# Split-float32r products for the first attention's scores and values, PE warm-up matmuls, and a regrouped fold with new PE, ACT and DVE step orders

A Trainium2 kernel in raw Bass, reviewed for correctness before it was run.

## The reference

~~~python
import numpy as np
import jax
import jax.numpy as jnp
def _softmax(x, axis=-1):
    return jax.nn.softmax(x, axis=axis)
def _gelu(x):
    return jax.nn.gelu(x, approximate=True)
def _silu(x):
    return jax.nn.silu(x)
def _sigmoid(x):
    return jax.nn.sigmoid(x)
def _layernorm(x, axis=-1, eps=1e-05):
    m = jnp.mean(x, axis=axis, keepdims=True)
    v = jnp.var(x, axis=axis, keepdims=True)
    return (x - m) / jnp.sqrt(v + eps)
def _scatter_add(tgt, idx, src, axis=0):
    return tgt.at[idx].add(src)
def _segment_sum(src, seg, n):
    return jax.ops.segment_sum(src, seg, n)
kernel_name = 'mk_conv_seq_d2_conv_nhwc512_r4_f7cdb4'
def setup_inputs(seed: int=0):
    np.random.seed(seed)
    _w = jnp.asarray
    def _rec_inputs():
        import jax
        import jax.numpy as jnp
        _gk = jax.random.key(seed)
        x = 7.22e-05 + 1 * jax.random.normal(jax.random.fold_in(_gk, 1), (4, 16, 16, 128), jnp.float32)
        return x
    x = _rec_inputs()
    def _L0_conv_setup():
        import jax, jax.numpy as jnp
        import numpy as np
        B, H, W, C = (4, 16, 16, 128)
        EPS = 0.001
        key = jax.random.key(seed)
        ks = jax.random.split(key, 16)
        c8, c2 = (C // 8, C // 2)
        sc = lambda fan_in: 1.0 / np.sqrt(fan_in)
        inp = {'x': jax.random.normal(ks[0], (B, H, W, C), dtype=jnp.float32), 'wf': jax.random.normal(ks[1], (C, c8), dtype=jnp.float32) * sc(C), 'bf': jnp.zeros((c8,), jnp.float32), 'wg': jax.random.normal(ks[2], (C, c8), dtype=jnp.float32) * sc(C), 'bg': jnp.zeros((c8,), jnp.float32), 'wh': jax.random.normal(ks[3], (C, c2), dtype=jnp.float32) * sc(C), 'bh': jnp.zeros((c2,), jnp.float32), 'wo': jax.random.normal(ks[4], (c2, C), dtype=jnp.float32) * sc(c2), 'bo': jnp.zeros((C,), jnp.float32), 'gamma': jax.random.normal(ks[5], (1,), dtype=jnp.float32) * 0.05, 'wc': jax.random.normal(ks[6], (2 * C, C), dtype=jnp.float32) * sc(2 * C), 'bc': jnp.zeros((C,), jnp.float32), 'bn_scale': jnp.ones((C,), jnp.float32), 'bn_bias': jnp.zeros((C,), jnp.float32), 'bn_mean': jnp.zeros((C,), jnp.float32), 'bn_var': jnp.ones((C,), jnp.float32)}
        return inp
    _L0_conv_all = _L0_conv_setup()
    _L0_conv_in = {k: v for k, v in _L0_conv_all.items() if k in ('wf', 'bf', 'wg', 'bg', 'wh', 'bh', 'wo', 'bo', 'gamma', 'wc', 'bc', 'bn_scale', 'bn_bias', 'bn_mean', 'bn_var')}
    del _L0_conv_all
    def _L1_conv_setup():
        import jax, jax.numpy as jnp
        import numpy as np
        B, H, W, C = (4, 16, 16, 128)
        LN_EPS = 0.001
        key = jax.random.key(seed)
        ks = jax.random.split(key, 10)
        s = 1.0 / np.sqrt(C)
        return {'x': jax.random.normal(ks[0], (B, H, W, C), dtype=jnp.float32), 'ln_g': jnp.ones((C,), jnp.float32), 'ln_b': jnp.zeros((C,), jnp.float32), 'Wq': jax.random.normal(ks[1], (C, C), jnp.float32) * s, 'bq': jnp.zeros((C,), jnp.float32), 'Wk': jax.random.normal(ks[2], (C, C), jnp.float32) * s, 'bk': jnp.zeros((C,), jnp.float32), 'Wv': jax.random.normal(ks[3], (C, C), jnp.float32) * s, 'bv': jnp.zeros((C,), jnp.float32), 'Wp': jax.random.normal(ks[4], (C, C), jnp.float32) * s, 'bp': jnp.zeros((C,), jnp.float32)}
    _L1_conv_all = _L1_conv_setup()
    _L1_conv_in = {k: v for k, v in _L1_conv_all.items() if k in ('ln_g', 'ln_b', 'Wq', 'bq', 'Wk', 'bk', 'Wv', 'bv', 'Wp', 'bp')}
    del _L1_conv_all
    return {'x': x, 'L0_conv_wf': _L0_conv_in['wf'], 'L0_conv_bf': _L0_conv_in['bf'], 'L0_conv_wg': _L0_conv_in['wg'], 'L0_conv_bg': _L0_conv_in['bg'], 'L0_conv_wh': _L0_conv_in['wh'], 'L0_conv_bh': _L0_conv_in['bh'], 'L0_conv_wo': _L0_conv_in['wo'], 'L0_conv_bo': _L0_conv_in['bo'], 'L0_conv_gamma': _L0_conv_in['gamma'], 'L0_conv_wc': _L0_conv_in['wc'], 'L0_conv_bc': _L0_conv_in['bc'], 'L0_conv_bn_scale': _L0_conv_in['bn_scale'], 'L0_conv_bn_bias': _L0_conv_in['bn_bias'], 'L0_conv_bn_mean': _L0_conv_in['bn_mean'], 'L0_conv_bn_var': _L0_conv_in['bn_var'], 'L1_conv_ln_g': _L1_conv_in['ln_g'], 'L1_conv_ln_b': _L1_conv_in['ln_b'], 'L1_conv_Wq': _L1_conv_in['Wq'], 'L1_conv_bq': _L1_conv_in['bq'], 'L1_conv_Wk': _L1_conv_in['Wk'], 'L1_conv_bk': _L1_conv_in['bk'], 'L1_conv_Wv': _L1_conv_in['Wv'], 'L1_conv_bv': _L1_conv_in['bv'], 'L1_conv_Wp': _L1_conv_in['Wp'], 'L1_conv_bp': _L1_conv_in['bp']}
def reference(x, L0_conv_wf, L0_conv_bf, L0_conv_wg, L0_conv_bg, L0_conv_wh, L0_conv_bh, L0_conv_wo, L0_conv_bo, L0_conv_gamma, L0_conv_wc, L0_conv_bc, L0_conv_bn_scale, L0_conv_bn_bias, L0_conv_bn_mean, L0_conv_bn_var, L1_conv_ln_g, L1_conv_ln_b, L1_conv_Wq, L1_conv_bq, L1_conv_Wk, L1_conv_bk, L1_conv_Wv, L1_conv_bv, L1_conv_Wp, L1_conv_bp):
    import jax
    import jax.numpy as jnp
    def _L0_conv_ref(x, wf, bf, wg, bg, wh, bh, wo, bo, gamma, wc, bc, bn_scale, bn_bias, bn_mean, bn_var):
        import jax, jax.numpy as jnp
        import numpy as np
        B, H, W, C = (4, 16, 16, 128)
        EPS = 0.001
        b, h, w, c = x.shape
        n = h * w
        xf = x.reshape(b, n, c)
        f = xf @ wf + bf
        g = xf @ wg + bg
        hv = xf @ wh + bh
        s = jnp.einsum('bnd,bmd->bnm', g, f)
        beta = jax.nn.softmax(s, axis=-1)
        o = jnp.einsum('bnm,bmd->bnd', beta, hv)
        o = o @ wo + bo
        att = gamma * o + xf
        cat = jnp.concatenate([att, xf], axis=-1)
        y = cat @ wc + bc
        y = (y - bn_mean) * (bn_scale / jnp.sqrt(bn_var + EPS)) + bn_bias
        y = jax.nn.relu(y)
        return y.reshape(b, h, w, c)
    def _L1_conv_ref(x, ln_g, ln_b, Wq, bq, Wk, bk, Wv, bv, Wp, bp):
        import jax, jax.numpy as jnp
        import numpy as np
        B, H, W, C = (4, 16, 16, 128)
        LN_EPS = 0.001
        b, h_, w_, c = x.shape
        n = h_ * w_
        mu = jnp.mean(x, axis=-1, keepdims=True)
        var = jnp.var(x, axis=-1, keepdims=True)
        hn = (x - mu) * jax.lax.rsqrt(var + LN_EPS) * ln_g + ln_b
        hf = hn.reshape(b, n, c)
        q = hf @ Wq + bq
        k = hf @ Wk + bk
        v = hf @ Wv + bv
        scale = 1.0 / jnp.sqrt(jnp.asarray(c, x.dtype))
        scores = jnp.einsum('bqc,bkc->bqk', q, k) * scale
        attn = jax.nn.softmax(scores, axis=-1)
        o = jnp.einsum('bqk,bkc->bqc', attn, v)
        o = o @ Wp + bp
        return x + o.reshape(b, h_, w_, c)
    def _gn(v, G=32, eps=1e-05):
        B_, H_, W_, C_ = v.shape
        g = v.reshape(B_, H_, W_, G, C_ // G)
        m = jnp.mean(g, axis=(1, 2, 4), keepdims=True)
        s = jnp.var(g, axis=(1, 2, 4), keepdims=True)
        return ((g - m) / jnp.sqrt(s + eps)).reshape(v.shape)
    def _ln_c(v, eps=1e-06):
        m = jnp.mean(v, axis=-1, keepdims=True)
        s = jnp.var(v, axis=-1, keepdims=True)
        return (v - m) / jnp.sqrt(s + eps)
    def _ln_t(v, eps=1e-05):
        m = jnp.mean(v, axis=-1, keepdims=True)
        s = jnp.var(v, axis=-1, keepdims=True)
        return (v - m) / jnp.sqrt(s + eps)
    def _to_tokens(v):
        B_, H_, W_, C_ = v.shape
        return v.reshape(B_, H_ * W_, C_)
    def _from_tokens(t, like):
        return t.reshape(like.shape)
    x = _L0_conv_ref(x, L0_conv_wf, L0_conv_bf, L0_conv_wg, L0_conv_bg, L0_conv_wh, L0_conv_bh, L0_conv_wo, L0_conv_bo, L0_conv_gamma, L0_conv_wc, L0_conv_bc, L0_conv_bn_scale, L0_conv_bn_bias, L0_conv_bn_mean, L0_conv_bn_var)
    x = _L1_conv_ref(x, L1_conv_ln_g, L1_conv_ln_b, L1_conv_Wq, L1_conv_bq, L1_conv_Wk, L1_conv_bk, L1_conv_Wv, L1_conv_bv, L1_conv_Wp, L1_conv_bp)
    return x
_drawn_inputs = setup_inputs
def setup_inputs(seed=0):
    import zlib
    import numpy as np
    out = dict(_drawn_inputs(seed))
    spreads = {'L0_conv_bf': (0.0, 2.0),
     'L0_conv_bg': (0.0, 0.8),
     'L0_conv_bh': (0.0, 0.8),
     'L0_conv_bo': (0.0, 2.0),
     'L0_conv_bc': (0.0, 0.1),
     'L0_conv_bn_scale': (1.0, 0.2),
     'L0_conv_bn_bias': (0.0, 0.1),
     'L0_conv_bn_mean': (0.0, 0.1),
     'L0_conv_bn_var': (1.0, 0.2),
     'L1_conv_ln_g': (1.0, 0.2),
     'L1_conv_ln_b': (0.0, 0.1),
     'L1_conv_bq': (0.0, 0.431),
     'L1_conv_bk': (0.0, 2.0),
     'L1_conv_bv': (0.0, 0.1),
     'L1_conv_bp': (0.0, 0.1)}
    factors = {'L0_conv_wf': 4.028, 'L0_conv_wg': 4.104, 'L0_conv_wh': 3.891, 'L0_conv_wo': 3.969}
    for name, (base, spread) in spreads.items():
        noise = np.random.default_rng([zlib.crc32(name.encode()), seed]).standard_normal(out[name].shape)
        drawn = base * np.exp(spread * noise) if base else spread * noise
        out[name] = jnp.asarray(drawn.astype(out[name].dtype))
    for name, factor in factors.items():
        out[name] = (out[name] * factor).astype(out[name].dtype)
    return out
~~~

## The kernel before

This version passed the check below.

~~~python
from contextlib import ExitStack
import concourse.bass as bass
from concourse import mybir
F32 = mybir.dt.float32
ALU = mybir.AluOpType
ACT = mybir.ActivationFunctionType
AX_X = mybir.AxisListType.X
P = 128
IMAGES = 4
TOKENS = 256
TILES = TOKENS // P
C = 128
CK = C // 8
CV = C // 2
BLOCK = 32
VW = C + 2
ATTENTIONS = 2 * IMAGES
BN_EPS = 1e-3
LN_EPS = 1e-3
SCORE_SCALE = float(C) ** -0.5
X0, FG_W, COLS = 0, IMAGES * TOKENS, IMAGES * TOKENS + 2 * BLOCK
COL_NAMES = ["bf", "bg", "gamma", "bo", "ln_g", "ln_b", "bq", "bk", "bv", "bp",
             "bn_var", "bn_scale", "bc", "bn_mean", "bn_bias"]
FIRST_W = COLS + len(COL_NAMES)
FOLD0 = ["wo", "wh_t", "bh", "wc_top", "wc_top_t", "wc_bottom_t", "identity"]
FOLD0_W = (len(FOLD0) - 1) * C + 1
FOLD1 = ["wv_t", "wp", "wq", "wk"]
PE_ORDER = """FG0 FOLD0 X0 S0 S1 X1 FOLD1 T0 X2 S2 M0 T1 X3 S3 M1 T2 H0 M2 T3 Q0 H1 V4 M3 S4 Q1 H2
              V5 T4 S5 Q2 H3 V6 M4 T5 S6 Q3 V7 M5 T6 S7 M6 T7 M7""".split()
ACT_ORDER = """FG0 FOLD0 V0 E0 E1 V1 FOLD1 P0 V2 E2 P1 V3 E3 P2 P3 Q0 V4 E4 Q1
               V5 P4 E5 Q2 V6 P5 E6 Q3 V7 P6 E7 P7""".split()
DVE_ORDER = """FG0 FOLD0 N0 N1 FOLD1 P0 N2 O0 P1 N3 O1 P2 L0 O2 P3 L1 H0 K0 O3 N4 L2 H1 K1
               P4 N5 L3 H2 K2 O4 P5 N6 H3 K3 O5 P6 N7 O6 P7 O7""".split()
def attention_blocks(nc, first, fold0, fold1, out):
    with ExitStack() as ctx:
        def sb(name, shape):
            return ctx.enter_context(nc.sbuf_tensor(name, shape, F32))
        def bank(name):
            return ctx.enter_context(nc.psum_tensor(name, [P, 512], F32))
        def sem(name):
            return ctx.enter_context(nc.semaphore(name))
        first_sb = sb("first_sb", [P, FIRST_W])
        fold0_sb = sb("fold0_sb", [P, FOLD0_W])
        fold1_sb = sb("fold1_sb", [P, len(FOLD1) * C])
        minus_half = sb("minus_half", [P, TILES])
        var_eps = sb("var_eps", [P, 1])
        power = sb("power", [P, 1])
        bn_a = sb("bn_a", [P, 1])
        gamma_a = sb("gamma_a", [P, 1])
        centre = sb("centre", [P, 1])
        shift = sb("shift", [P, 1])
        both_t = sb("both_t", [P, C])
        wh_wo_t = sb("wh_wo_t", [P, C + 1])
        w1_t = sb("w1_t", [P, C])
        w2_t = sb("w2_t", [P, C])
        const0_col = sb("const0_col", [P, 1])
        w1w2 = sb("w1w2", [P, 2 * C])
        const0 = sb("const0", [P, TILES, C])
        wvp = sb("wvp", [P, C])
        const1 = sb("const1", [P, TILES, C])
        f_all = sb("f_all", [P, TOKENS])
        g_all = sb("g_all", [P, TOKENS])
        values = sb("values", [P, ATTENTIONS, TILES, 2, VW])
        xw2 = sb("xw2", [P, IMAGES, TILES, C])
        neg_max = sb("neg_max", [P, ATTENTIONS, TILES])
        probs = sb("probs", [P, ATTENTIONS, TILES, TOKENS])
        probs_t = sb("probs_t", [P, ATTENTIONS, TILES, TOKENS])
        inv_sum = sb("inv_sum", [P, ATTENTIONS, TILES])
        pre = sb("pre", [P, IMAGES, TILES, C])
        y = sb("y", [P, IMAGES, TILES, C])
        y_const = sb("y_const", [P, IMAGES, TILES, C])
        stats = sb("stats", [P, IMAGES, TILES, 6])
        mean_var = sb("mean_var", [P, IMAGES, TILES, 2])
        ln_var = sb("ln_var", [P, IMAGES, TILES])
        rstd = sb("rstd", [P, IMAGES, TILES])
        normed = sb("normed", [P, IMAGES, TILES, C])
        h_t = sb("h_t", [P, IMAGES, TOKENS])
        q_t = sb("q_t", [P, IMAGES, TOKENS])
        bq_s = sb("bq_s", [P, 1])
        k_t = sb("k_t", [P, IMAGES, TOKENS])
        result = sb("result", [P, IMAGES, TILES, C])
        score_bank = [bank(f"score_bank{i}") for i in range(2)]
        turn_bank = [bank(f"turn_bank{t}") for t in range(TILES)]
        mix_bank = bank("mix_bank")
        value_bank = bank("value_bank")
        q_bank = bank("q_bank")
        k_bank = bank("k_bank")
        x_t = first_sb[:, X0:X0 + IMAGES * TOKENS]
        wf2 = first_sb[:, FG_W:FG_W + BLOCK]
        wg2 = first_sb[:, FG_W + BLOCK:FG_W + 2 * BLOCK]
        col = {n: first_sb[:, COLS + i:COLS + i + 1] for i, n in enumerate(COL_NAMES)}
        w, at = {}, 0
        for n in FOLD0:
            w[n] = fold0_sb[:, at:at + (1 if n == "bh" else C)]
            at += 1 if n == "bh" else C
        for i, n in enumerate(FOLD1):
            w[n] = fold1_sb[:, i * C:(i + 1) * C]
        wh_t_bh = fold0_sb[0:CV, C:2 * C + 1]
        identity = w["identity"]
        first_in, fold0_in, fold1_in = (sem(n) for n in ("first_in", "fold0_in", "fold1_in"))
        half_set = sem("half_set")
        ones_set = sem("ones_set")
        fg_made = sem("fg_made")
        f_ready = sem("f_ready")
        g_ready = sem("g_ready")
        bq_scaled = sem("bq_scaled")
        eps_added = sem("eps_added")
        powered = sem("powered")
        a_ready = sem("a_ready")
        gamma_a_ready = sem("gamma_a_ready")
        centred = sem("centred")
        shift_ready = sem("shift_ready")
        both_added = sem("both_added")
        wh_wo_made = sem("wh_wo_made")
        wh_wo_ready = sem("wh_wo_ready")
        w1_t_made = sem("w1_t_made")
        w1_t_ready = sem("w1_t_ready")
        w2_t_ready = sem("w2_t_ready")
        const0_col_ready = sem("const0_col_ready")
        w1w2_made = sem("w1w2_made")
        w1w2_ready = sem("w1w2_ready")
        const0_made = sem("const0_made")
        const0_ready = sem("const0_ready")
        wvp_made = sem("wvp_made")
        wvp_ready = sem("wvp_ready")
        const1_made = sem("const1_made")
        const1_ready = sem("const1_ready")
        scores_made = sem("scores_made")
        max_ready = sem("max_ready")
        probs_ready = sem("probs_ready")
        turned = sem("turned")
        turned0_ready = sem("turned0_ready")
        turned1_ready = sem("turned1_ready")
        xv_made = sem("xv_made")
        values_ready = sem("values_ready")
        xw2_ready = sem("xw2_ready")
        mixed = sem("mixed")
        inv_ready = sem("inv_ready")
        mix_read = sem("mix_read")
        relu_ready = sem("relu_ready")
        y_const_ready = sem("y_const_ready")
        stats_ready = sem("stats_ready")
        mean_ready = sem("mean_ready")
        ln_eps_added = sem("ln_eps_added")
        rstd_ready = sem("rstd_ready")
        normed_ready = sem("normed_ready")
        h_turned = sem("h_turned")
        h_ready = sem("h_ready")
        qk_made = sem("qk_made")
        q_ready = sem("q_ready")
        k_ready = sem("k_ready")
        stored = sem("stored")
        block = ctx.enter_context(nc.Block())
        @block.sync
        def _(sp):
            sp.dma_start(first_sb[:], first).then_inc(first_in, 16)
            sp.dma_start(fold1_sb[:], fold1).then_inc(fold1_in, 16)
            for b in range(IMAGES):
                sp.wait_ge(mix_read, TILES * (IMAGES + b + 1))
                sp.dma_start(out[b].rearrange("(t p) c -> p t c", p=P), result[:, b]).then_inc(stored, 16)
            sp.wait_ge(stored, 16 * IMAGES)
        def scores_of(j, t):
            return score_bank[j % 2][:, t * TOKENS:(t + 1) * TOKENS]
        @block.gpsimd
        def _(pool):
            pool.memset(minus_half[:], -0.5).then_inc(half_set, 1)
            pool.memset(values[:, :, :, 0, C:VW], 1.0).then_inc(ones_set, 1)
            pool.wait_ge(half_set, 1)
            pool.wait_ge(eps_added, 1)
            pool.tensor_tensor(out=power[:], in0=var_eps[:], in1=minus_half[:, 0:1], op=ALU.pow).then_inc(powered, 1)
            for b in range(IMAGES):
                if b == 0:
                    pool.wait_ge(const0_ready, TILES)
                pool.wait_ge(values_ready, b + 1)
                pool.tensor_tensor(out=xw2[:, b], in0=values[:, b, :, 1, 0:C], in1=const0[:], op=ALU.add).then_inc(xw2_ready, 1)
            for b in range(IMAGES):
                pool.wait_ge(ln_eps_added, b + 1)
                pool.tensor_tensor(out=rstd[:, b], in0=ln_var[:, b], in1=minus_half[:, 0:TILES],
                                   op=ALU.pow).then_inc(rstd_ready, 1)
                if b == 0:
                    pool.wait_ge(const1_ready, TILES)
                pool.wait_ge(relu_ready, b + 1)
                pool.tensor_tensor(out=y_const[:, b], in0=y[:, b], in1=const1[:], op=ALU.add).then_inc(y_const_ready, 1)
        @block.scalar
        def _(act):
            act.dma_start(fold0_sb[:], fold0).then_inc(fold0_in, 16)
            def take_g(_):
                act.wait_ge(first_in, 16)
                act.wait_ge(fg_made, 2)
                act.activation(g_all[:], k_bank[:, 0:TOKENS], ACT.Identity,
                               bias=col["bg"]).then_inc(g_ready, 1)
            def take_folds(n):
                if n == 0:
                    act.wait_ge(wh_wo_made, 1)
                    act.activation(wh_wo_t[:], mix_bank[:, 0:C + 1], ACT.Copy).then_inc(wh_wo_ready, 1)
                    act.wait_ge(w1w2_made, 1)
                    act.activation(w1w2[:], mix_bank[:, 0:2 * C], ACT.Copy).then_inc(w1w2_ready, 1)
                else:
                    act.wait_ge(wvp_made, 1)
                    act.activation(wvp[:], turn_bank[1][:, 0:C], ACT.Copy).then_inc(wvp_ready, 1)
            def exponentials(j):
                act.wait_ge(scores_made, TILES * (j + 1))
                act.wait_ge(max_ready, j + 1)
                for t in range(TILES):
                    act.activation(probs[:, j, t], scores_of(j, t), ACT.Exp,
                                   bias=neg_max[:, j, t:t + 1]).then_inc(probs_ready, 1)
            def take_values(j):
                act.wait_ge(xv_made, j + 1)
                act.wait_ge(ones_set, 1)
                kinds = 2 if j < IMAGES else 1
                made = value_bank[:, 0:TILES * kinds * C].rearrange("p (t k n) -> p t k n", t=TILES, k=kinds)
                act.activation(values[:, j, :, 0:kinds, 0:C], made, ACT.Copy).then_inc(values_ready, 1)
            def take_turned(j):
                act.wait_ge(turned, TILES * (j + 1))
                act.activation(probs_t[:, j, 1], turn_bank[1][:, 0:TOKENS], ACT.Copy).then_inc(turned1_ready, 1)
            def take_q(b):
                act.wait_ge(qk_made, 2 * b + 1)
                act.wait_ge(bq_scaled, 1)
                act.activation(q_t[:, b], q_bank[:, 0:TOKENS], ACT.Identity, bias=bq_s[:],
                               scale=SCORE_SCALE).then_inc(q_ready, 1)
            steps = {"FG": take_g, "FOLD": take_folds, "E": exponentials, "V": take_values,
                     "P": take_turned, "Q": take_q}
            for step in ACT_ORDER:
                steps[step[:-1]](int(step[-1]))
        @block.vector
        def _(dve):
            def take_f(_):
                dve.wait_ge(first_in, 16)
                dve.wait_ge(fg_made, 1)
                dve.tensor_scalar(f_all[:], q_bank[:, 0:TOKENS], col["bf"], None, ALU.add).then_inc(f_ready, 1)
                dve.tensor_scalar(bq_s[:], col["bq"], SCORE_SCALE, None, ALU.mult).then_inc(bq_scaled, 1)
            def folds(n):
                if n == 0:
                    dve.wait_ge(first_in, 16)
                    dve.tensor_scalar(var_eps[:], col["bn_var"], BN_EPS, None, ALU.add).then_inc(eps_added, 1)
                    dve.tensor_tensor(out=centre[:], in0=col["bc"], in1=col["bn_mean"], op=ALU.subtract).then_inc(centred, 1)
                    dve.wait_ge(fold0_in, 16)
                    dve.tensor_tensor(out=both_t[:], in0=w["wc_top_t"], in1=w["wc_bottom_t"],
                                      op=ALU.add).then_inc(both_added, 1)
                    dve.wait_ge(powered, 1)
                    dve.tensor_tensor(out=bn_a[:], in0=power[:], in1=col["bn_scale"], op=ALU.mult).then_inc(a_ready, 1)
                    dve.wait_ge(a_ready, 1)
                    dve.tensor_tensor(out=gamma_a[:], in0=bn_a[:], in1=col["gamma"], op=ALU.mult).then_inc(gamma_a_ready, 1)
                    dve.wait_ge(centred, 1)
                    dve.scalar_tensor_tensor(out=shift[:], in0=centre[:], scalar=bn_a[:], in1=col["bn_bias"],
                                             op0=ALU.mult, op1=ALU.add).then_inc(shift_ready, 1)
                    dve.wait_ge(both_added, 1)
                    dve.tensor_scalar(w2_t[:], both_t[:], bn_a[:], None, ALU.mult).then_inc(w2_t_ready, 1)
                    dve.wait_ge(gamma_a_ready, 1)
                    dve.wait_ge(w1_t_made, 1)
                    dve.tensor_scalar(w1_t[:], value_bank[:, 0:C], gamma_a[:], None, ALU.mult).then_inc(w1_t_ready, 1)
                    dve.wait_ge(shift_ready, 1)
                    dve.scalar_tensor_tensor(out=const0_col[:], in0=value_bank[:, C:C + 1], scalar=gamma_a[:],
                                             in1=shift[:], op0=ALU.mult, op1=ALU.add).then_inc(const0_col_ready, 1)
                    dve.wait_ge(const0_made, 1)
                    for t in range(TILES):
                        dve.tensor_copy(const0[:, t], turn_bank[0][:, 0:C]).then_inc(const0_ready, 1)
                else:
                    dve.wait_ge(const1_made, 1)
                    for t in range(TILES):
                        dve.tensor_copy(const1[:, t], mix_bank[:, 0:C]).then_inc(const1_ready, 1)
            def maxima(j):
                dve.wait_ge(scores_made, TILES * (j + 1))
                dve.tensor_reduce(neg_max[:, j], score_bank[j % 2][:].rearrange("p (t m) -> p t m", t=TILES),
                                  AX_X, ALU.max, negate=True).then_inc(max_ready, 1)
            def take_turned(j):
                dve.wait_ge(turned, TILES * j + 1)
                dve.tensor_copy(probs_t[:, j, 0], turn_bank[0][:, 0:TOKENS]).then_inc(turned0_ready, 1)
            def take_mixed(j):
                b, last = j % IMAGES, j >= IMAGES
                dve.wait_ge(mixed, j + 1)
                made = mix_bank[:, 0:TILES * VW].rearrange("p (t n) -> p t n", t=TILES)
                dve.reciprocal(inv_sum[:, j], made[:, :, C]).then_inc(inv_ready, 1)
                dve.wait_ge(inv_ready, j + 1)
                if last:
                    dve.wait_ge(y_const_ready, b + 1)
                else:
                    dve.wait_ge(xw2_ready, b + 1)
                for t in range(TILES):
                    dve.scalar_tensor_tensor(out=(result if last else pre)[:, b, t], in0=made[:, t, 0:C],
                                             scalar=inv_sum[:, j, t:t + 1],
                                             in1=(y_const if last else xw2)[:, b, t],
                                             op0=ALU.mult, op1=ALU.add).then_inc(mix_read, 1)
                if last:
                    return
                dve.wait_ge(mix_read, TILES * (j + 1))
                dve.tensor_scalar(y[:, b], pre[:, b], 0.0, None, ALU.max).then_inc(relu_ready, 1)
                dve.wait_ge(relu_ready, b + 1)
                for t in range(TILES):
                    dve.bn_stats(stats[:, b, t], y[:, b, t]).then_inc(stats_ready, 1)
                for t in range(TILES):
                    dve.wait_ge(stats_ready, TILES * b + t + 1)
                    dve.bn_aggr(mean_var[:, b, t], stats[:, b, t]).then_inc(mean_ready, 1)
                dve.wait_ge(mean_ready, TILES * (b + 1))
                dve.tensor_scalar(ln_var[:, b], mean_var[:, b, :, 1], LN_EPS, None, ALU.add).then_inc(ln_eps_added, 1)
            def normalise(b):
                dve.wait_ge(rstd_ready, b + 1)
                for t in range(TILES):
                    dve.tensor_scalar(normed[:, b, t], y[:, b, t], mean_var[:, b, t, 0:1], rstd[:, b, t:t + 1],
                                      ALU.subtract, ALU.mult).then_inc(normed_ready, 1)
            def take_h(b):
                dve.wait_ge(h_turned, b + 1)
                dve.tensor_scalar(h_t[:, b], q_bank[:, 0:TOKENS], col["ln_g"], col["ln_b"],
                                  ALU.mult, ALU.add).then_inc(h_ready, 1)
            def take_k(b):
                dve.wait_ge(qk_made, 2 * b + 2)
                dve.tensor_scalar(k_t[:, b], k_bank[:, 0:TOKENS], col["bk"], None, ALU.add).then_inc(k_ready, 1)
            steps = {"FG": take_f, "FOLD": folds, "N": maxima, "P": take_turned,
                     "O": take_mixed, "L": normalise, "H": take_h, "K": take_k}
            for step in DVE_ORDER:
                steps[step[:-1]](int(step[-1]))
        @block.tensor
        def _(pe):
            def make_fg(_):
                pe.wait_ge(first_in, 16)
                for n, weights in enumerate((wf2, wg2)):
                    for b in range(IMAGES):
                        mm = pe.matmul((q_bank, k_bank)[n][BLOCK * b:BLOCK * (b + 1), 0:TOKENS], weights,
                                       x_t[:, b * TOKENS:(b + 1) * TOKENS], start=True, stop=True)
                    mm.then_inc(fg_made, 1)
            def fold(n):
                if n == 0:
                    pe.wait_ge(fold0_in, 16)
                    pe.matmul(mix_bank[:, 0:C + 1], w["wo"][0:CV, :], wh_t_bh, start=True, stop=True)
                    pe.wait_ge(first_in, 16)
                    pe.matmul(mix_bank[:, C:C + 1], identity, col["bo"], start=False, stop=True,
                              skip_group_check=True).then_inc(wh_wo_made, 1)
                    pe.wait_ge(wh_wo_ready, 1)
                    pe.matmul(value_bank[:, 0:C + 1], w["wc_top"], wh_wo_t[:], start=True, stop=True).then_inc(w1_t_made, 1)
                    pe.wait_ge(w1_t_ready, 1)
                    pe.transpose(mix_bank[:, 0:C], w1_t[:], identity)
                    pe.wait_ge(w2_t_ready, 1)
                    pe.transpose(mix_bank[:, C:2 * C], w2_t[:], identity).then_inc(w1w2_made, 1)
                    pe.wait_ge(const0_col_ready, 1)
                    pe.matmul(turn_bank[0][:, 0:C], const0_col[:].to_broadcast([P, P]), identity,
                              start=True, stop=True).then_inc(const0_made, 1)
                else:
                    pe.wait_ge(fold1_in, 16)
                    pe.matmul(turn_bank[1][:, 0:C], w["wv_t"], w["wp"], start=True, stop=True).then_inc(wvp_made, 1)
                    pe.wait_ge(w1w2_ready, 1)
                    pe.matmul(mix_bank[:, 0:C], col["bv"].to_broadcast([P, P]), w["wp"], start=True, stop=False)
                    pe.matmul(mix_bank[:, 0:C], col["bp"].to_broadcast([P, P]), identity,
                              start=False, stop=True).then_inc(const1_made, 1)
            def make_scores(j):
                if j >= 2:
                    pe.wait_ge(probs_ready, TILES * (j - 1))
                if j < IMAGES:
                    if j == 0:
                        pe.wait_ge(f_ready, 1)
                        pe.wait_ge(g_ready, 1)
                    at = BLOCK * j
                    queries, keys = g_all[at:at + CK, :], f_all[at:at + CK, :]
                else:
                    b = j - IMAGES
                    pe.wait_ge(q_ready, b + 1)
                    pe.wait_ge(k_ready, b + 1)
                    queries, keys = q_t[:, b], k_t[:, b]
                for t in range(TILES):
                    pe.matmul(scores_of(j, t), queries[:, t * P:(t + 1) * P], keys, start=True,
                              stop=True).then_inc(scores_made, 1)
            def make_xv(j):
                if j == 0:
                    pe.wait_ge(w1w2_ready, 1)
                    pe.wait_ge(const0_col_ready, 1)
                else:
                    pe.wait_ge(values_ready, j)
                if j < IMAGES:
                    tokens, weights, span = x_t[:, j * TOKENS:(j + 1) * TOKENS], w1w2[:], 2 * C
                else:
                    if j == IMAGES:
                        pe.wait_ge(wvp_ready, 1)
                    pe.wait_ge(h_ready, j - IMAGES + 1)
                    tokens, weights, span = h_t[:, j - IMAGES], wvp[:], C
                for t in range(TILES):
                    mm = pe.matmul(value_bank[:, t * span:(t + 1) * span], tokens[:, t * P:(t + 1) * P], weights,
                                   start=True, stop=True)
                mm.then_inc(xv_made, 1)
            def turn(j):
                for t in range(TILES):
                    if j >= 1:
                        pe.wait_ge((turned0_ready, turned1_ready)[t], j)
                    elif t == 0:
                        pe.wait_ge(const0_ready, TILES)
                    else:
                        pe.wait_ge(wvp_ready, 1)
                    pe.wait_ge(probs_ready, TILES * j + t + 1)
                    for m in range(TILES):
                        mm = pe.transpose(turn_bank[t][:, m * P:(m + 1) * P], probs[:, j, t, m * P:(m + 1) * P], identity)
                    mm.then_inc(turned, 1)
            def mix(j):
                if j == 0:
                    pe.wait_ge(ones_set, 1)
                    pe.wait_ge(const1_ready, TILES)
                else:
                    pe.wait_ge(mix_read, TILES * j)
                pe.wait_ge(values_ready, j + 1)
                for t in range(TILES):
                    pe.wait_ge((turned0_ready, turned1_ready)[t], j + 1)
                    for m in range(TILES):
                        mm = pe.matmul(mix_bank[:, t * VW:t * VW + C + 1], probs_t[:, j, t, m * P:(m + 1) * P],
                                       values[:, j, m, 0, 0:C + 1], start=(m == 0), stop=(m == TILES - 1))
                mm.then_inc(mixed, 1)
            def turn_h(b):
                if b == 0:
                    pe.wait_ge(f_ready, 1)
                else:
                    pe.wait_ge(q_ready, b)
                for t in range(TILES):
                    pe.wait_ge(normed_ready, TILES * b + t + 1)
                    mm = pe.transpose(q_bank[:, t * P:(t + 1) * P], normed[:, b, t], identity)
                mm.then_inc(h_turned, 1)
            def make_qk(b):
                if b == 0:
                    pe.wait_ge(fold1_in, 16)
                pe.wait_ge(h_ready, b + 1)
                if b == 0:
                    pe.wait_ge(g_ready, 1)
                else:
                    pe.wait_ge(k_ready, b)
                for out_bank, name in ((q_bank, "wq"), (k_bank, "wk")):
                    pe.matmul(out_bank[:, 0:TOKENS], w[name], h_t[:, b], start=True,
                              stop=True).then_inc(qk_made, 1)
            steps = {"FG": make_fg, "FOLD": fold, "S": make_scores, "X": make_xv, "V": make_xv, "T": turn,
                     "M": mix, "H": turn_h, "Q": make_qk}
            for step in PE_ORDER:
                steps[step[:-1]](int(step[-1]))
OUT_SHAPE = (IMAGES, 16, 16, C)
def kernel(**inputs):
    import numpy as np
    import concourse.bacc as bacc
    from concourse.bass_utils import run_bass_kernel_spmd
    given = {n.removeprefix("L0_conv_").removeprefix("L1_conv_"): np.asarray(a) for n, a in inputs.items()}
    def padded(a, columns):
        out = np.zeros((P, columns), np.float32)
        out[:a.shape[0], :a.shape[1]] = a
        return out
    def column(name):
        a = given[name].reshape(-1)
        if name in ("bf", "bg"):
            a = np.tile(a, P // CK)
        if name == "gamma":
            a = np.tile(a, P)
        return padded(a[:, None], 1)
    wc = given["wc"]
    blocks = {
        "wo": given["wo"], "wh_t": given["wh"].T, "bh": given["bh"][:, None], "wc_top": wc[:C], "wc_top_t": wc[:C].T,
        "wc_bottom_t": wc[C:].T, "identity": np.eye(C),
        "wv_t": given["Wv"].T, "wp": given["Wp"], "wq": given["Wq"], "wk": given["Wk"],
    }
    arrays = {
        "first": np.concatenate([given["x"].reshape(IMAGES * TOKENS, C).T]
                                + [given[n] for n in ("wf", "wf", "wg", "wg")]
                                + [column(n) for n in COL_NAMES], axis=1),
        "fold0": np.concatenate([padded(blocks[n], blocks[n].shape[1]) for n in FOLD0], axis=1),
        "fold1": np.concatenate([blocks[n] for n in FOLD1], axis=1),
    }
    arrays = {n: np.ascontiguousarray(a) for n, a in arrays.items()}
    nc = bacc.Bacc("TRN2", target_bir_lowering=False, num_devices=1)
    args = [nc.dram_tensor(n, a.shape, F32, kind="ExternalInput").ap() for n, a in arrays.items()]
    out = nc.dram_tensor("out", (IMAGES, TOKENS, C), F32, kind="ExternalOutput").ap()
    attention_blocks(nc, *args, out)
    got = run_bass_kernel_spmd(nc, [arrays], core_ids=[0])
    return got.results[0]["out"].reshape(OUT_SHAPE)
~~~

## The change

The change replaces the fp32 matmuls of the first layer's scores and value products with float32r matmuls on operands split into a high and a low part, so accuracy stays near fp32. For the scores, each 32-row block already holds f and g twice, so `f_parts` carries rounded f in its lower 16 rows and the remainder in its upper 16; two K=32 matmuls then give all four partial products. The fold is cut into small steps and the three engine orders are rearranged so that PE has work while DVE prepares operands. Eight bf16 matmuls on zeros keep PE busy while the inputs load.

~~~diff
--- before.py
+++ after.py
@@ -1,8 +1,10 @@
 from contextlib import ExitStack
 import concourse.bass as bass
 from concourse import mybir
 F32 = mybir.dt.float32
+F32R = mybir.dt.float32r
+BF16 = mybir.dt.bfloat16
 ALU = mybir.AluOpType
 ACT = mybir.ActivationFunctionType
 AX_X = mybir.AxisListType.X
 P = 128
@@ -14,28 +16,29 @@
 CV = C // 2
 BLOCK = 32
 VW = C + 2
 ATTENTIONS = 2 * IMAGES
+WARM_UPS = 8
 BN_EPS = 1e-3
 LN_EPS = 1e-3
 SCORE_SCALE = float(C) ** -0.5
 X0, FG_W, COLS = 0, IMAGES * TOKENS, IMAGES * TOKENS + 2 * BLOCK
 COL_NAMES = ["bf", "bg", "gamma", "bo", "ln_g", "ln_b", "bq", "bk", "bv", "bp",
-             "bn_var", "bn_scale", "bc", "bn_mean", "bn_bias"]
+             "bn_var", "bn_scale", "bc", "bn_mean", "bn_bias", "low_half"]
 FIRST_W = COLS + len(COL_NAMES)
 FOLD0 = ["wo", "wh_t", "bh", "wc_top", "wc_top_t", "wc_bottom_t", "identity"]
 FOLD0_W = (len(FOLD0) - 1) * C + 1
 FOLD1 = ["wv_t", "wp", "wq", "wk"]
-PE_ORDER = """FG0 FOLD0 X0 S0 S1 X1 FOLD1 T0 X2 S2 M0 T1 X3 S3 M1 T2 H0 M2 T3 Q0 H1 V4 M3 S4 Q1 H2
+PE_ORDER = """W0 F0 A0 S0 B0 S1 K0 C0 D0 X0 J0 X1 T0 S2 X2 T1 M0 S3 X3 M1 T2 H0 M2 T3 Q0 H1 V4 M3 S4 Q1 H2
               V5 T4 S5 Q2 H3 V6 M4 T5 S6 Q3 V7 M5 T6 S7 M6 T7 M7""".split()
-ACT_ORDER = """FG0 FOLD0 V0 E0 E1 V1 FOLD1 P0 V2 E2 P1 V3 E3 P2 P3 Q0 V4 E4 Q1
+ACT_ORDER = """G0 A0 C0 K0 E0 V0 E1 V1 P0 V2 E2 P1 V3 E3 P2 P3 Q0 V4 E4 Q1
                V5 P4 E5 Q2 V6 P5 E6 Q3 V7 P6 E7 P7""".split()
-DVE_ORDER = """FG0 FOLD0 N0 N1 FOLD1 P0 N2 O0 P1 N3 O1 P2 L0 O2 P3 L1 H0 K0 O3 N4 L2 H1 K1
-               P4 N5 L3 H2 K2 O4 P5 N6 H3 K3 O5 P6 N7 O6 P7 O7""".split()
+DVE_ORDER = """A0 F0 G0 B0 C0 X0 D0 I0 N0 J0 N1 X1 P0 X2 N2 X3 P1 N3 O0 P2 L0 O1 P3 H0 L1 K0 O2 N4 H1 L2 K1
+               P4 N5 O3 H2 L3 K2 P5 O4 N6 H3 K3 P6 O5 N7 P7 O6 O7""".split()
 def attention_blocks(nc, first, fold0, fold1, out):
     with ExitStack() as ctx:
-        def sb(name, shape):
-            return ctx.enter_context(nc.sbuf_tensor(name, shape, F32))
+        def sb(name, shape, dtype=F32):
+            return ctx.enter_context(nc.sbuf_tensor(name, shape, dtype))
         def bank(name):
             return ctx.enter_context(nc.psum_tensor(name, [P, 512], F32))
         def sem(name):
             return ctx.enter_context(nc.semaphore(name))
@@ -53,14 +56,22 @@
         wh_wo_t = sb("wh_wo_t", [P, C + 1])
         w1_t = sb("w1_t", [P, C])
         w2_t = sb("w2_t", [P, C])
         const0_col = sb("const0_col", [P, 1])
-        w1w2 = sb("w1w2", [P, 2 * C])
+        w1w2_high = sb("w1w2_high", [P, 2 * C], F32R)
+        w1w2_low = sb("w1w2_low", [P, 2 * C], F32R)
+        x_high = sb("x_high", [P, IMAGES, TOKENS], F32R)
+        x_low = sb("x_low", [P, IMAGES, TOKENS], F32R)
+        zeros = sb("zeros", [P, 512], BF16)
         const0 = sb("const0", [P, TILES, C])
         wvp = sb("wvp", [P, C])
         const1 = sb("const1", [P, TILES, C])
         f_all = sb("f_all", [P, TOKENS])
         g_all = sb("g_all", [P, TOKENS])
+        f_high = sb("f_high", [P, TOKENS], F32R)
+        f_parts = sb("f_parts", [P, TOKENS], F32R)
+        g_high = sb("g_high", [P, TOKENS], F32R)
+        g_low = sb("g_low", [P, TOKENS], F32R)
         values = sb("values", [P, ATTENTIONS, TILES, 2, VW])
         xw2 = sb("xw2", [P, IMAGES, TILES, C])
         neg_max = sb("neg_max", [P, ATTENTIONS, TILES])
         probs = sb("probs", [P, ATTENTIONS, TILES, TOKENS])
@@ -100,10 +111,17 @@
         first_in, fold0_in, fold1_in = (sem(n) for n in ("first_in", "fold0_in", "fold1_in"))
         half_set = sem("half_set")
         ones_set = sem("ones_set")
         fg_made = sem("fg_made")
+        zeros_set = sem("zeros_set")
         f_ready = sem("f_ready")
+        f_high_ready = sem("f_high_ready")
+        f_parts_ready = sem("f_parts_ready")
         g_ready = sem("g_ready")
+        g_high_ready = sem("g_high_ready")
+        g_low_ready = sem("g_low_ready")
+        x_high_ready = sem("x_high_ready")
+        x_low_ready = sem("x_low_ready")
         bq_scaled = sem("bq_scaled")
         eps_added = sem("eps_added")
         powered = sem("powered")
         a_ready = sem("a_ready")
@@ -117,9 +135,10 @@
         w1_t_ready = sem("w1_t_ready")
         w2_t_ready = sem("w2_t_ready")
         const0_col_ready = sem("const0_col_ready")
         w1w2_made = sem("w1w2_made")
-        w1w2_ready = sem("w1w2_ready")
+        w1w2_high_ready = sem("w1w2_high_ready")
+        w1w2_low_ready = sem("w1w2_low_ready")
         const0_made = sem("const0_made")
         const0_ready = sem("const0_ready")
         wvp_made = sem("wvp_made")
         wvp_ready = sem("wvp_ready")
@@ -162,8 +181,9 @@
         def scores_of(j, t):
             return score_bank[j % 2][:, t * TOKENS:(t + 1) * TOKENS]
         @block.gpsimd
         def _(pool):
+            pool.memset(zeros[:], 0.0).then_inc(zeros_set, 1)
             pool.memset(minus_half[:], -0.5).then_inc(half_set, 1)
             pool.memset(values[:, :, :, 0, C:VW], 1.0).then_inc(ones_set, 1)
             pool.wait_ge(half_set, 1)
             pool.wait_ge(eps_added, 1)
@@ -186,19 +206,21 @@
             act.dma_start(fold0_sb[:], fold0).then_inc(fold0_in, 16)
             def take_g(_):
                 act.wait_ge(first_in, 16)
                 act.wait_ge(fg_made, 2)
+                act.activation(g_high[:], k_bank[:, 0:TOKENS], ACT.Identity,
+                               bias=col["bg"]).then_inc(g_high_ready, 1)
                 act.activation(g_all[:], k_bank[:, 0:TOKENS], ACT.Identity,
                                bias=col["bg"]).then_inc(g_ready, 1)
-            def take_folds(n):
-                if n == 0:
-                    act.wait_ge(wh_wo_made, 1)
-                    act.activation(wh_wo_t[:], mix_bank[:, 0:C + 1], ACT.Copy).then_inc(wh_wo_ready, 1)
-                    act.wait_ge(w1w2_made, 1)
-                    act.activation(w1w2[:], mix_bank[:, 0:2 * C], ACT.Copy).then_inc(w1w2_ready, 1)
-                else:
-                    act.wait_ge(wvp_made, 1)
-                    act.activation(wvp[:], turn_bank[1][:, 0:C], ACT.Copy).then_inc(wvp_ready, 1)
+            def take_wh_wo(_):
+                act.wait_ge(wh_wo_made, 1)
+                act.activation(wh_wo_t[:], mix_bank[:, 0:C + 1], ACT.Copy).then_inc(wh_wo_ready, 1)
+            def take_w1w2(_):
+                act.wait_ge(w1w2_made, 1)
+                act.activation(w1w2_high[:], mix_bank[:, 0:2 * C], ACT.Copy).then_inc(w1w2_high_ready, 1)
+            def take_wvp(_):
+                act.wait_ge(wvp_made, 1)
+                act.activation(wvp[:], turn_bank[1][:, 0:C], ACT.Copy).then_inc(wvp_ready, 1)
             def exponentials(j):
                 act.wait_ge(scores_made, TILES * (j + 1))
                 act.wait_ge(max_ready, j + 1)
                 for t in range(TILES):
@@ -217,9 +239,9 @@
                 act.wait_ge(qk_made, 2 * b + 1)
                 act.wait_ge(bq_scaled, 1)
                 act.activation(q_t[:, b], q_bank[:, 0:TOKENS], ACT.Identity, bias=bq_s[:],
                                scale=SCORE_SCALE).then_inc(q_ready, 1)
-            steps = {"FG": take_g, "FOLD": take_folds, "E": exponentials, "V": take_values,
+            steps = {"G": take_g, "A": take_wh_wo, "C": take_w1w2, "K": take_wvp, "E": exponentials, "V": take_values,
                      "P": take_turned, "Q": take_q}
             for step in ACT_ORDER:
                 steps[step[:-1]](int(step[-1]))
         @block.vector
@@ -227,39 +249,62 @@
             def take_f(_):
                 dve.wait_ge(first_in, 16)
                 dve.wait_ge(fg_made, 1)
                 dve.tensor_scalar(f_all[:], q_bank[:, 0:TOKENS], col["bf"], None, ALU.add).then_inc(f_ready, 1)
+                dve.wait_ge(f_ready, 1)
+                dve.tensor_copy(f_high[:], f_all[:]).then_inc(f_high_ready, 1)
+                dve.wait_ge(f_high_ready, 1)
+                dve.scalar_tensor_tensor(out=f_parts[:], in0=f_high[:].bitcast(F32), scalar=col["low_half"], in1=f_all[:],
+                                         op0=ALU.mult, op1=ALU.add).then_inc(f_parts_ready, 1)
+            def split_g(_):
+                dve.wait_ge(g_high_ready, 1)
+                dve.wait_ge(g_ready, 1)
+                dve.tensor_tensor(out=g_low[:], in0=g_all[:], in1=g_high[:].bitcast(F32),
+                                  op=ALU.subtract).then_inc(g_low_ready, 1)
+            def split_x(b):
+                dve.wait_ge(first_in, 16)
+                x_b = x_t[:, b * TOKENS:(b + 1) * TOKENS]
+                dve.tensor_copy(x_high[:, b], x_b).then_inc(x_high_ready, 1)
+                dve.wait_ge(x_high_ready, b + 1)
+                dve.tensor_tensor(out=x_low[:, b], in0=x_b, in1=x_high[:, b].bitcast(F32),
+                                  op=ALU.subtract).then_inc(x_low_ready, 1)
+            def fold_norm(_):
+                dve.wait_ge(first_in, 16)
+                dve.tensor_scalar(var_eps[:], col["bn_var"], BN_EPS, None, ALU.add).then_inc(eps_added, 1)
+                dve.tensor_tensor(out=centre[:], in0=col["bc"], in1=col["bn_mean"], op=ALU.subtract).then_inc(centred, 1)
                 dve.tensor_scalar(bq_s[:], col["bq"], SCORE_SCALE, None, ALU.mult).then_inc(bq_scaled, 1)
-            def folds(n):
-                if n == 0:
-                    dve.wait_ge(first_in, 16)
-                    dve.tensor_scalar(var_eps[:], col["bn_var"], BN_EPS, None, ALU.add).then_inc(eps_added, 1)
-                    dve.tensor_tensor(out=centre[:], in0=col["bc"], in1=col["bn_mean"], op=ALU.subtract).then_inc(centred, 1)
-                    dve.wait_ge(fold0_in, 16)
-                    dve.tensor_tensor(out=both_t[:], in0=w["wc_top_t"], in1=w["wc_bottom_t"],
-                                      op=ALU.add).then_inc(both_added, 1)
-                    dve.wait_ge(powered, 1)
-                    dve.tensor_tensor(out=bn_a[:], in0=power[:], in1=col["bn_scale"], op=ALU.mult).then_inc(a_ready, 1)
-                    dve.wait_ge(a_ready, 1)
-                    dve.tensor_tensor(out=gamma_a[:], in0=bn_a[:], in1=col["gamma"], op=ALU.mult).then_inc(gamma_a_ready, 1)
-                    dve.wait_ge(centred, 1)
-                    dve.scalar_tensor_tensor(out=shift[:], in0=centre[:], scalar=bn_a[:], in1=col["bn_bias"],
-                                             op0=ALU.mult, op1=ALU.add).then_inc(shift_ready, 1)
-                    dve.wait_ge(both_added, 1)
-                    dve.tensor_scalar(w2_t[:], both_t[:], bn_a[:], None, ALU.mult).then_inc(w2_t_ready, 1)
-                    dve.wait_ge(gamma_a_ready, 1)
-                    dve.wait_ge(w1_t_made, 1)
-                    dve.tensor_scalar(w1_t[:], value_bank[:, 0:C], gamma_a[:], None, ALU.mult).then_inc(w1_t_ready, 1)
-                    dve.wait_ge(shift_ready, 1)
-                    dve.scalar_tensor_tensor(out=const0_col[:], in0=value_bank[:, C:C + 1], scalar=gamma_a[:],
-                                             in1=shift[:], op0=ALU.mult, op1=ALU.add).then_inc(const0_col_ready, 1)
-                    dve.wait_ge(const0_made, 1)
-                    for t in range(TILES):
-                        dve.tensor_copy(const0[:, t], turn_bank[0][:, 0:C]).then_inc(const0_ready, 1)
-                else:
-                    dve.wait_ge(const1_made, 1)
-                    for t in range(TILES):
-                        dve.tensor_copy(const1[:, t], mix_bank[:, 0:C]).then_inc(const1_ready, 1)
+            def fold_a(_):
+                dve.wait_ge(fold0_in, 16)
+                dve.tensor_tensor(out=both_t[:], in0=w["wc_top_t"], in1=w["wc_bottom_t"],
+                                  op=ALU.add).then_inc(both_added, 1)
+                dve.wait_ge(powered, 1)
+                dve.tensor_tensor(out=bn_a[:], in0=power[:], in1=col["bn_scale"], op=ALU.mult).then_inc(a_ready, 1)
+                dve.wait_ge(a_ready, 1)
+                dve.tensor_tensor(out=gamma_a[:], in0=bn_a[:], in1=col["gamma"], op=ALU.mult).then_inc(gamma_a_ready, 1)
+                dve.wait_ge(centred, 1)
+                dve.scalar_tensor_tensor(out=shift[:], in0=centre[:], scalar=bn_a[:], in1=col["bn_bias"],
+                                         op0=ALU.mult, op1=ALU.add).then_inc(shift_ready, 1)
+                dve.wait_ge(both_added, 1)
+                dve.tensor_scalar(w2_t[:], both_t[:], bn_a[:], None, ALU.mult).then_inc(w2_t_ready, 1)
+            def fold_w1(_):
+                dve.wait_ge(gamma_a_ready, 1)
+                dve.wait_ge(w1_t_made, 1)
+                dve.tensor_scalar(w1_t[:], value_bank[:, 0:C], gamma_a[:], None, ALU.mult).then_inc(w1_t_ready, 1)
+                dve.wait_ge(shift_ready, 1)
+                dve.scalar_tensor_tensor(out=const0_col[:], in0=value_bank[:, C:C + 1], scalar=gamma_a[:],
+                                         in1=shift[:], op0=ALU.mult, op1=ALU.add).then_inc(const0_col_ready, 1)
+            def split_w1w2(_):
+                dve.wait_ge(w1w2_high_ready, 1)
+                dve.tensor_tensor(out=w1w2_low[:], in0=mix_bank[:, 0:2 * C], in1=w1w2_high[:].bitcast(F32),
+                                  op=ALU.subtract).then_inc(w1w2_low_ready, 1)
+            def take_const0(_):
+                dve.wait_ge(const0_made, 1)
+                for t in range(TILES):
+                    dve.tensor_copy(const0[:, t], turn_bank[0][:, 0:C]).then_inc(const0_ready, 1)
+            def take_const1(_):
+                dve.wait_ge(const1_made, 1)
+                for t in range(TILES):
+                    dve.tensor_copy(const1[:, t], mix_bank[:, 0:C]).then_inc(const1_ready, 1)
             def maxima(j):
                 dve.wait_ge(scores_made, TILES * (j + 1))
                 dve.tensor_reduce(neg_max[:, j], score_bank[j % 2][:].rearrange("p (t m) -> p t m", t=TILES),
                                   AX_X, ALU.max, negate=True).then_inc(max_ready, 1)
@@ -304,77 +349,92 @@
                                   ALU.mult, ALU.add).then_inc(h_ready, 1)
             def take_k(b):
                 dve.wait_ge(qk_made, 2 * b + 2)
                 dve.tensor_scalar(k_t[:, b], k_bank[:, 0:TOKENS], col["bk"], None, ALU.add).then_inc(k_ready, 1)
-            steps = {"FG": take_f, "FOLD": folds, "N": maxima, "P": take_turned,
+            steps = {"F": take_f, "G": split_g, "X": split_x, "A": fold_norm, "B": fold_a, "C": fold_w1,
+                     "D": split_w1w2, "I": take_const0, "J": take_const1, "N": maxima, "P": take_turned,
                      "O": take_mixed, "L": normalise, "H": take_h, "K": take_k}
             for step in DVE_ORDER:
                 steps[step[:-1]](int(step[-1]))
         @block.tensor
         def _(pe):
+            def warm_up(_):
+                pe.wait_ge(zeros_set, 1)
+                for _ in range(WARM_UPS):
+                    pe.matmul(score_bank[1][:], zeros[:, 0:P], zeros[:], start=True, stop=True)
             def make_fg(_):
                 pe.wait_ge(first_in, 16)
                 for n, weights in enumerate((wf2, wg2)):
                     for b in range(IMAGES):
                         mm = pe.matmul((q_bank, k_bank)[n][BLOCK * b:BLOCK * (b + 1), 0:TOKENS], weights,
                                        x_t[:, b * TOKENS:(b + 1) * TOKENS], start=True, stop=True)
                     mm.then_inc(fg_made, 1)
-            def fold(n):
-                if n == 0:
-                    pe.wait_ge(fold0_in, 16)
-                    pe.matmul(mix_bank[:, 0:C + 1], w["wo"][0:CV, :], wh_t_bh, start=True, stop=True)
-                    pe.wait_ge(first_in, 16)
-                    pe.matmul(mix_bank[:, C:C + 1], identity, col["bo"], start=False, stop=True,
-                              skip_group_check=True).then_inc(wh_wo_made, 1)
-                    pe.wait_ge(wh_wo_ready, 1)
-                    pe.matmul(value_bank[:, 0:C + 1], w["wc_top"], wh_wo_t[:], start=True, stop=True).then_inc(w1_t_made, 1)
-                    pe.wait_ge(w1_t_ready, 1)
-                    pe.transpose(mix_bank[:, 0:C], w1_t[:], identity)
-                    pe.wait_ge(w2_t_ready, 1)
-                    pe.transpose(mix_bank[:, C:2 * C], w2_t[:], identity).then_inc(w1w2_made, 1)
-                    pe.wait_ge(const0_col_ready, 1)
-                    pe.matmul(turn_bank[0][:, 0:C], const0_col[:].to_broadcast([P, P]), identity,
-                              start=True, stop=True).then_inc(const0_made, 1)
-                else:
-                    pe.wait_ge(fold1_in, 16)
-                    pe.matmul(turn_bank[1][:, 0:C], w["wv_t"], w["wp"], start=True, stop=True).then_inc(wvp_made, 1)
-                    pe.wait_ge(w1w2_ready, 1)
-                    pe.matmul(mix_bank[:, 0:C], col["bv"].to_broadcast([P, P]), w["wp"], start=True, stop=False)
-                    pe.matmul(mix_bank[:, 0:C], col["bp"].to_broadcast([P, P]), identity,
-                              start=False, stop=True).then_inc(const1_made, 1)
+            def fold_wh_wo(_):
+                pe.wait_ge(fold0_in, 16)
+                pe.matmul(mix_bank[:, 0:C + 1], w["wo"][0:CV, :], wh_t_bh, start=True, stop=True)
+                pe.wait_ge(first_in, 16)
+                pe.matmul(mix_bank[:, C:C + 1], identity, col["bo"], start=False, stop=True,
+                          skip_group_check=True).then_inc(wh_wo_made, 1)
+            def fold_w1(_):
+                pe.wait_ge(wh_wo_ready, 1)
+                pe.matmul(value_bank[:, 0:C + 1], w["wc_top"], wh_wo_t[:], start=True, stop=True).then_inc(w1_t_made, 1)
+            def turn_w1w2(_):
+                pe.wait_ge(w1_t_ready, 1)
+                pe.transpose(mix_bank[:, 0:C], w1_t[:], identity)
+                pe.wait_ge(w2_t_ready, 1)
+                pe.transpose(mix_bank[:, C:2 * C], w2_t[:], identity).then_inc(w1w2_made, 1)
+            def spread_const0(_):
+                pe.wait_ge(const0_col_ready, 1)
+                pe.matmul(turn_bank[0][:, 0:C], const0_col[:].to_broadcast([P, P]), identity,
+                          start=True, stop=True).then_inc(const0_made, 1)
+            def fold_wvp(_):
+                pe.wait_ge(fold1_in, 16)
+                pe.matmul(turn_bank[1][:, 0:C], w["wv_t"], w["wp"], start=True, stop=True).then_inc(wvp_made, 1)
+            def spread_const1(_):
+                pe.wait_ge(w1w2_low_ready, 1)
+                pe.matmul(mix_bank[:, 0:C], col["bv"].to_broadcast([P, P]), w["wp"], start=True, stop=False)
+                pe.matmul(mix_bank[:, 0:C], col["bp"].to_broadcast([P, P]), identity,
+                          start=False, stop=True).then_inc(const1_made, 1)
             def make_scores(j):
                 if j >= 2:
                     pe.wait_ge(probs_ready, TILES * (j - 1))
                 if j < IMAGES:
                     if j == 0:
-                        pe.wait_ge(f_ready, 1)
-                        pe.wait_ge(g_ready, 1)
-                    at = BLOCK * j
-                    queries, keys = g_all[at:at + CK, :], f_all[at:at + CK, :]
+                        pe.wait_ge(f_parts_ready, 1)
+                        pe.wait_ge(g_high_ready, 1)
+                        pe.wait_ge(g_low_ready, 1)
+                    at = slice(BLOCK * j, BLOCK * (j + 1))
+                    parts = [(g_high[at, :], f_parts[at, :]), (g_low[at, :], f_parts[at, :])]
                 else:
                     b = j - IMAGES
                     pe.wait_ge(q_ready, b + 1)
                     pe.wait_ge(k_ready, b + 1)
-                    queries, keys = q_t[:, b], k_t[:, b]
-                for t in range(TILES):
-                    pe.matmul(scores_of(j, t), queries[:, t * P:(t + 1) * P], keys, start=True,
-                              stop=True).then_inc(scores_made, 1)
+                    parts = [(q_t[:, b], k_t[:, b])]
+                for t in range(TILES):
+                    for n, (queries, keys) in enumerate(parts):
+                        mm = pe.matmul(scores_of(j, t), queries[:, t * P:(t + 1) * P], keys, start=(n == 0),
+                                       stop=(n == len(parts) - 1))
+                    mm.then_inc(scores_made, 1)
             def make_xv(j):
                 if j == 0:
-                    pe.wait_ge(w1w2_ready, 1)
+                    pe.wait_ge(w1w2_high_ready, 1)
+                    pe.wait_ge(w1w2_low_ready, 1)
                     pe.wait_ge(const0_col_ready, 1)
                 else:
                     pe.wait_ge(values_ready, j)
                 if j < IMAGES:
-                    tokens, weights, span = x_t[:, j * TOKENS:(j + 1) * TOKENS], w1w2[:], 2 * C
+                    pe.wait_ge(x_high_ready, j + 1)
+                    pe.wait_ge(x_low_ready, j + 1)
+                    parts, span = [(x_high[:, j], w1w2_high[:]), (x_high[:, j], w1w2_low[:]), (x_low[:, j], w1w2_high[:])], 2 * C
                 else:
                     if j == IMAGES:
                         pe.wait_ge(wvp_ready, 1)
                     pe.wait_ge(h_ready, j - IMAGES + 1)
-                    tokens, weights, span = h_t[:, j - IMAGES], wvp[:], C
-                for t in range(TILES):
-                    mm = pe.matmul(value_bank[:, t * span:(t + 1) * span], tokens[:, t * P:(t + 1) * P], weights,
-                                   start=True, stop=True)
+                    parts, span = [(h_t[:, j - IMAGES], wvp[:])], C
+                for t in range(TILES):
+                    for n, (tokens, weights) in enumerate(parts):
+                        mm = pe.matmul(value_bank[:, t * span:(t + 1) * span], tokens[:, t * P:(t + 1) * P], weights,
+                                       start=(n == 0), stop=(n == len(parts) - 1))
                 mm.then_inc(xv_made, 1)
             def turn(j):
                 for t in range(TILES):
                     if j >= 1:
@@ -419,9 +479,10 @@
                     pe.wait_ge(k_ready, b)
                 for out_bank, name in ((q_bank, "wq"), (k_bank, "wk")):
                     pe.matmul(out_bank[:, 0:TOKENS], w[name], h_t[:, b], start=True,
                               stop=True).then_inc(qk_made, 1)
-            steps = {"FG": make_fg, "FOLD": fold, "S": make_scores, "X": make_xv, "V": make_xv, "T": turn,
+            steps = {"W": warm_up, "F": make_fg, "A": fold_wh_wo, "B": fold_w1, "C": turn_w1w2, "D": spread_const0,
+                     "K": fold_wvp, "J": spread_const1, "S": make_scores, "X": make_xv, "V": make_xv, "T": turn,
                      "M": mix, "H": turn_h, "Q": make_qk}
             for step in PE_ORDER:
                 steps[step[:-1]](int(step[-1]))
 OUT_SHAPE = (IMAGES, 16, 16, C)
@@ -434,8 +495,10 @@
         out = np.zeros((P, columns), np.float32)
         out[:a.shape[0], :a.shape[1]] = a
         return out
     def column(name):
+        if name == "low_half":
+            return -(np.arange(P) % BLOCK >= CK).astype(np.float32)[:, None]
         a = given[name].reshape(-1)
         if name in ("bf", "bg"):
             a = np.tile(a, P // CK)
         if name == "gamma":
~~~

## The check

The check is the build for the chip, then a run in the instruction-level simulator with its race detector on. The run must end, and the outputs must be finite and agree with the reference within bounds. The ways it can end:

A. it passes
B. a data race: two accesses to the same memory (SBUF, PSUM or DRAM) that nothing orders, a PSUM bank conflict among them
C. a semaphore race: a wait that different increments can meet, or an increment or clear that is not ordered with a wait and can change what the wait sees
D. deadlock or hang: instructions wait on each other for ever, whether the build finds the cycle, the simulator stops, or the run times out
E. NaN or inf turns up in an output or on the way
F. wrong values: finite, but they differ from the reference by more than the check allows
G. a read of memory that was never written or still holds another tile's data, or an access out of bounds
H. the build refuses the kernel: no space, an operand or instruction that the hardware rules do not allow, or a check of the builder such as low-precision accumulation
I. the chip stops the program with an error

## The review, before the run

**Split arithmetic.**
- `low_half` is -1 where `p % 32 >= 16`, otherwise -0.0. `f_high*low_half + f_all` therefore gives f in rows 0–15 (rounded on the F32R write) and f − f_high in rows 16–31.
- `wf2` and `wg2` hold their weights twice and the bias column is tiled 8 times, so rows 16–31 repeat rows 0–15. All 128 partitions of `q_bank` and `k_bank` are written, so K=32 reads no unwritten bytes.
- g_high·f_parts plus g_low·f_parts covers all four products. The value path drops only x_low·w_low, which is second order.
- The sum stays correct whichever way ACT and DVE round, because each low part is taken from the stored high part through `.bitcast(F32)`.

**float32r legality.**
- Both operands of each such matmul are F32R and every one is produced by an instruction with an F32R output.
- Outputs cover 128 partitions from partition 0 and 256 columns inside one bank.
- Row starts 0/32/64/96 were already used with fp32. `split_w1w2` has a single PSUM input.
- This place deserves the least trust, since nothing shown proves the builder accepts K=32 float32r at partition 96.

**Accumulation groups.** In `make_scores` and `make_xv`, the parts of one t finish (`stop` on the last) before t=1 issues `start=True` in the same bank. The Trainium skill's PSUM page says a start clears written bits, not data, so the closed t=0 half survives.

**PSUM reuse.**
- mix_bank: A0 write, ACT copy, C0 transposes, ACT `w1w2_high`, DVE `w1w2_low`, J0. DVE reads after `w1w2_high_ready`. J0 waits `w1w2_low_ready`, and X0 has already waited for both. M0 waits `const1_ready` ≥ 2.
- value_bank: X0 waits `const0_col_ready`, the last DVE read. Later trips wait `values_ready` ≥ j.
- turn_bank: T0 waits `const0_ready` ≥ 2 and `wvp_ready`.
- k_bank is read twice by ACT. S0 waits `g_high_ready` and Q0 waits `g_ready`.
- q_bank: only `f_all` reads it, and H0 waits `f_ready`.
- score_bank[1]: warm-ups and S1 are both PE writes in issue order, and nothing reads the zeros. PE waits `zeros_set`.

**Same-engine DVE chains.** f_all, f_high and f_parts have a wait between each pair. x_low waits `x_high_ready` ≥ b+1. `bn_a`, `gamma_a`, `shift`, `w2_t` and `const0_col` keep their waits. `bq_s` has moved but still raises `bq_scaled`.

**Deadlock, start-up.**
- S0 needs DVE A0 F0 G0 and ACT G0, which need only first_in and fg_made.
- PE C0 needs DVE B0 and C0; the latter needs PE B0, which waits on ACT A0.
- DVE X0 precedes D0, so PE X0 has x_low_ready = 1.
- DVE I0 precedes N0 and needs PE D0, which is ahead of X0.
- X1 needs values_ready 1: ACT V0 follows E0, which needs N0, ahead of DVE J0.
- DVE X1 needs const1_made (PE J0) and scores_made 4. X2 needs turned 1, from T0. X3 needs scores_made 6, from S2. Each source precedes the PE step that consumes the split.

**Deadlock, later.**
- M1 needs mix_read 2 from O0, which follows P1 (turned 3, T1) and N3 (scores_made 8, S3). Both precede M1.
- M2 needs O1, behind P2 and L0. L0 needs Pool's rstd, which follows all four xw2, and X3 is issued before M1.
- Q0 needs DVE H0 behind P3 (turned 7, T3).
- Q1 needs H1 behind N4 (S4).
- Q2 needs H2 behind N5 (S5) and O3.
- Q3 needs H3 behind P5, O4, N6 (T5, M4, S6), all earlier on PE.
- M6 needs O5 (M5) behind P6 (T6).
- M7 needs O6 behind P7 (T7).
- No cycle appears, and every index 0–7 or 0–3 occurs once in each order.

**Semaphores.** Each compute semaphore has one incrementing engine. x_high_ready and x_low_ready reach 4, the largest wait.

**Space and layout.** PSUM stays at eight banks. The new SBUF tensors add roughly 15 KiB per partition to well under 128 KiB. `FIRST_W` follows `COL_NAMES`, and `column` returns the new column before the dictionary lookup.

A 0.82, B 0.03, C 0.01, D 0.02, E 0.01, F 0.04, G 0.01, H 0.05, I 0.01

Forecast: A.

## The result

The version passed the check.

## Why

The version passed the check. No earlier try and no run with a part left out is shown, so what follows rests on the code and this single result.

**Score split.** Each 32-row block holds f twice, because `wf2` repeats its weights and the bias column is tiled. `low_half` is -1 where `np.arange(P) % BLOCK >= CK` and a signed zero elsewhere. `f_high*low_half + f_all` therefore gives f in 16 rows, rounded on the F32R write, and the remainder in the other 16. The matmuls must take all 32 rows, which `at = slice(BLOCK * j, BLOCK * (j + 1))` does. Keeping the old `at + CK` end would have dropped the remainder of f without any error (not run).

**Value split.** The three pairs cover all products except `x_low` with `w1w2_low`, which is second order. Each low part subtracts a stored high part after a wait, as in `dve.wait_ge(x_high_ready, b + 1)`.

**Accumulation.** `start=(n == 0)` and `stop=(n == len(parts) - 1)` sit inside the loop over t, so one half of the bank is closed before the other opens. The Trainium skill's page "PSUM — Partial Sum Buffer" says a starting matmul clears the written bits of the whole bank but not its data. With the two loops exchanged, the second half's start would clear the first half's bits in mid-sum, and its next part would overwrite (not run).

**mix_bank.** The transposed weights in this bank now have two readers in turn.
- PE writes the transposes and raises `w1w2_made`.
- ACT reads and raises `w1w2_high_ready`.
- DVE waits for that, reads and raises `w1w2_low_ready`.
- `spread_const1` waits for the last of these before it writes. X0, earlier on PE, also waits for both, so in this order the order is held twice.

Had `spread_const1` stood ahead of X0 without its own wait, PE could have overwritten the bank under the DVE subtraction (not run).

**value_bank and k_bank.** X0 keeps `pe.wait_ge(const0_col_ready, 1)`, which follows the last DVE read of value_bank. ACT's second read of k_bank raises `g_ready`, and Q0 waits for it.

**Step orders.** DVE runs `N1 X1 P0 X2 N2`; PE runs `X0 J0 X1 T0 S2 X2`. DVE's X1 depends only on inputs already loaded, and it comes before P0. Exchanging them would have made a cycle. DVE's P0 would wait on `turned` from PE's T0, which stands behind PE's X1. PE's X1 would wait on `x_high_ready` reaching 2, from the DVE X1 now behind P0 (not run).

**Warm-up.** The eight matmuls write score_bank[1] on PE before S1 does, also on PE. Nothing reads the products they leave there, and `zeros_set` orders the memset before them.

**Not settled.** The pass shows neither the margin to the bounds nor whether the low parts were needed to stay inside them. How the simulator rounds on an F32R write is not shown. No timing is shown, so neither the warm-up nor the reordering is shown to help.

## On a chip

The size of the float32r rounding on a chip, both on the F32R writes and inside the matmul, is open; nothing shown measures it. The skill's TensorE page says sustained PE activity releases a clock gate, which is the ground for a warm-up, but whether these eight matmuls gain time is not run.

## The review in hindsight

The forecast was right. It was decided by following the new step orders by their counts. The review checked that every splitting step on DVE stands ahead of anything that depends on the PE step consuming it, and that mix_bank passes from ACT to DVE to PE through `w1w2_high_ready` and `w1w2_low_ready`.

There is one real slip in the reasoning. The review says the sum stays correct "whichever way ACT and DVE round, because each low part is taken from the stored high part". That holds for g, x and the weights, whose stored high parts are the ones multiplied.

It does not hold for f. `f_high` is never a matmul operand. The high rows of `f_parts` are rounded afresh by `scalar_tensor_tensor`, while the low rows subtract the `f_high` rounded by `tensor_copy`. The sum needs these two DVE roundings to agree, and the values in rows 16–31 to repeat those in rows 0–15. The review argued the second and not the first.

The place it trusted least, K=32 float32r at partition 96, was accepted by the build.

## What to carry to other kernels

When an operand is split into high and low parts, check that the low part subtracts the very value that is later multiplied; if the high part is rounded a second time elsewhere, the two roundings must agree. When one matmul becomes several accumulated parts, check that each group closes before another start touches the same bank and quadrant. When step orders change, take each step that produces an operand and confirm that nothing ahead of it on its engine waits for the consumer or for work behind the consumer.
